# A change to a kernel

A Trainium2 kernel in Tile for eight cores. Each change is traced through the code before it is run; then its result is given, and at the end why.

## The inputs

From the reference program:

~~~python
kernel_name = 'mk_prb_d1_jaxref_r8_7fb352'
~~~

The reference program's inputs, by name, type and shape, before any split over the cores:

~~~text
L0_attn_x: bfloat16 [4, 1024, 128]
L0_attn_ln1_w: bfloat16 [128]
L0_attn_ln1_b: bfloat16 [128]
L0_attn_wqkv_w: bfloat16 [128, 384]
L0_attn_wg_w: bfloat16 [128, 128]
L0_attn_wo_w: bfloat16 [128, 128]
L0_attn_gn_w: bfloat16 [2]
L0_attn_gn_b: bfloat16 [2]
L0_attn_ln2_w: bfloat16 [128]
L0_attn_ln2_b: bfloat16 [128]
L0_attn_w1_w: bfloat16 [128, 128]
L0_attn_w1_b: bfloat16 [128]
L0_attn_w2_w: bfloat16 [128, 128]
L0_attn_w2_b: bfloat16 [128]
L0_ffn_Wfc_s: bfloat16 [128, 512]
L0_ffn_bfc_s: bfloat16 [512]
L0_ffn_Wproj_s: bfloat16 [512, 128]
L0_ffn_bproj_s: bfloat16 [128]
L0_ffn_Wr: bfloat16 [128, 8]
L0_ffn_Wfc: bfloat16 [8, 128, 512]
L0_ffn_bfc: bfloat16 [8, 512]
L0_ffn_Wproj: bfloat16 [8, 512, 128]
L0_ffn_bproj: bfloat16 [8, 128]
~~~

## The kernel

This version passes the check below.

~~~python
import numpy as np
import concourse.bass as bass
import concourse.tile as tile
from concourse import mybir
from concourse.libnrt import (
    PhysicalAddress,
    get_dma_mask_from_physical,
    logical_to_physical_core_id,
)
BF = mybir.dt.bfloat16
F32 = mybir.dt.float32
ALU = mybir.AluOpType
ACTF = mybir.ActivationFunctionType
P = 128
S = 1024
HALF = 512
NJ = 4
HD = 64
ROT = 32
EPS = 1e-5
NE = 8
def input_shard_spec():
    return {"L0_attn_x": (("core_a", "core_b"), "hbm", None)}
def _bf16(a):
    import ml_dtypes
    return np.ascontiguousarray(np.asarray(a, np.float32).astype(ml_dtypes.bfloat16))
def _tables():
    half = np.arange(0, ROT, 2, dtype=np.float64)
    inv = 1.0 / 10000.0 ** (half / ROT)
    t = np.arange(S, dtype=np.float64)
    fr = np.repeat(t[:, None] * inv, 2, axis=-1)
    sv = (half + 0.4 * ROT) / (1.4 * ROT)
    sc = sv[None, :] ** (((t - S // 2) / 512.0)[:, None])
    sc = np.concatenate([sc, sc], -1)
    cos, sin = np.cos(fr), np.sin(fr)
    sgn = np.where(np.arange(ROT) % 2 == 0, -1.0, 1.0)
    tab = np.zeros((2, P, 4, HALF), np.float64)
    for h in range(2):
        g = 1.0 - 2.0 ** (-5.0 - h)
        for w, (scale, dec) in enumerate(
            ((sc, g ** (t - HALF)), (1.0 / sc, g ** (HALF - t)))
        ):
            C = np.ones((S, HD))
            Sn = np.zeros((S, HD))
            C[:, :ROT] = cos * scale
            Sn[:, :ROT] = sin * scale * sgn
            C *= dec[:, None]
            Sn *= dec[:, None]
            for c in range(2):
                r = slice(c * HALF, (c + 1) * HALF)
                tab[c, h * HD : (h + 1) * HD, 2 * w] = C[r].T
                tab[c, h * HD : (h + 1) * HD, 2 * w + 1] = Sn[r].T
    bd = np.zeros((2, P, P))
    bd[1, :HD, :HD] = 1.0
    bd[1, HD:, HD:] = 1.0
    return np.concatenate([tab.reshape(2, P, 4 * HALF), bd], axis=2)
def _consts():
    ident = np.eye(P)
    tri = np.triu(np.ones((P, P)))
    return np.concatenate([ident, tri, np.ones((P, P))], 1)
def kernel(tc: tile.TileContext, ins: dict, outs: list) -> None:
    nc = tc.nc
    x = ins["L0_attn_x"]
    out = outs[0]
    A = lambda n: ins["L0_attn_" + n]
    M = lambda n: ins["L0_ffn_" + n]
    tab_d = nc.inline_tensor(_bf16(_tables()), name="rot_tab")
    con_d = nc.inline_tensor(_bf16(_consts()), name="con_tab")
    blk = np.zeros((P, P), np.float32)
    blk[:HD, :HD] = 1.0 / 256.0
    blk[HD:, HD:] = 1.0 / 256.0
    blk_d = nc.inline_tensor(blk, name="blk_tab")
    import contextlib
    with contextlib.ExitStack() as st:
        cp = st.enter_context(tc.tile_pool(name="cp", bufs=1))
        hp = st.enter_context(tc.tile_pool(name="hp", bufs=3))
        psf = st.enter_context(tc.psum_pool(name="psf", bufs=2))
        psp = st.enter_context(tc.psum_pool(name="psp", bufs=2))
        psa = st.enter_context(tc.psum_pool(name="psa", bufs=1))
        pst = st.enter_context(tc.psum_pool(name="pst", bufs=3))
        def T(shape, dt, name):
            return cp.tile(list(shape), dt, name=name)
        def at(shape, dt=F32):
            return pst.tile(list(shape), dt, name="at", tag="at")
        warm = T([P, HALF], BF, "warm")
        nc.vector.memset(warm[:], 0.0)
        xt = T([P, NJ, P], BF, "xt")
        nc.sync.dma_start(out=xt[:], in_=x[0].rearrange("(p j) d -> p j d", j=NJ))
        con = T([P, 3 * P], BF, "con")
        nc.scalar.dma_start(out=con[:], in_=con_d[:, :])
        ident = con[:, 0:P]
        tri = con[:, P : 2 * P]
        ones = con[:, 2 * P : 3 * P]
        def pcol(eng, ap, name):
            t = T([P, 1], BF, name)
            eng.dma_start(out=t[:], in_=ap.rearrange("(p o) -> p o", o=1))
            return t
        pid = nc.sync.partition_id()
        par = pid % 2
        wqkv = T([P, 3, 2, HD], BF, "wqkv")
        wq_v = A("wqkv_w").rearrange("p (h t d) -> p t h d", h=2, t=3)
        for h in range(2):
            nc.sync.dma_start(out=wqkv[:, :, h, :], in_=wq_v[:, :, h, :])
        wfs = T([P, 512], BF, "wfs")
        nc.scalar.dma_start(out=wfs[:], in_=M("Wfc_s")[:, :])
        bf_all = T([P, 9, 4], BF, "bf_all")
        nc.scalar.dma_start(out=bf_all[:, 8, :], in_=M("bfc_s").rearrange("(p c) -> p c", c=4))
        ln1w = pcol(nc.sync, A("ln1_w"), "ln1w")
        ln1b = pcol(nc.sync, A("ln1_b"), "ln1b")
        wr = T([P, NE], BF, "wr")
        nc.scalar.dma_start(out=wr[:], in_=M("Wr")[:, :])
        wps = T([P, 4, P], BF, "wps")
        nc.scalar.dma_start(out=wps[:], in_=M("Wproj_s").rearrange("(p c) d -> p c d", c=4))
        nc.scalar.dma_start(out=bf_all[:, 0:8, :], in_=M("bfc").rearrange("e (p c) -> p e c", c=4))
        tab = T([P, 4 * HALF + P], BF, "tab")
        nc.sync.dma_start(
            out=tab[:], in_=tab_d[bass.ds(par, 1), :, :].rearrange("a p f -> p (a f)")
        )
        wg = T([P, P], BF, "wg")
        nc.sync.dma_start(out=wg[:], in_=A("wg_w")[:, :])
        wf = T([P, NE, 512], BF, "wf")
        wp = T([P, NE, 4, P], BF, "wp")
        def load_experts(e0):
            nc.sync.dma_start(
                out=wf[:, e0 : e0 + 2, :], in_=M("Wfc")[e0 : e0 + 2].rearrange("e p f -> p e f")
            )
            nc.sync.dma_start(
                out=wp[:, e0 : e0 + 2, :, :].rearrange("p e c d -> p e (c d)"),
                in_=M("Wproj")[e0 : e0 + 2].rearrange("e (p c) d -> p e (c d)", c=4),
            )
        load_experts(0)
        gnw = T([P, 1], BF, "gnw")
        gnb = T([P, 1], BF, "gnb")
        for t, ap in ((gnw, A("gn_w")), (gnb, A("gn_b"))):
            for h in range(2):
                nc.sync.dma_start(
                    out=t[h * HD : (h + 1) * HD, :],
                    in_=ap[h : h + 1].partition_broadcast(HD),
                )
        wo = T([P, P], BF, "wo")
        nc.sync.dma_start(out=wo[:], in_=A("wo_w")[:, :])
        load_experts(2)
        blk_t = T([P, P], F32, "blk_t")
        nc.sync.dma_start(out=blk_t[:], in_=blk_d[:, :])
        load_experts(4)
        load_experts(6)
        w1 = T([P, P], BF, "w1")
        nc.sync.dma_start(out=w1[:], in_=A("w1_w")[:, :])
        ln2w = pcol(nc.sync, A("ln2_w"), "ln2w")
        ln2b = pcol(nc.sync, A("ln2_b"), "ln2b")
        w1b = pcol(nc.sync, A("w1_b"), "w1b")
        w2 = T([P, P], BF, "w2")
        nc.sync.dma_start(out=w2[:], in_=A("w2_w")[:, :])
        bo = T([10, P], BF, "bo")
        nc.sync.dma_start(out=bo[0:8, :], in_=M("bproj")[:, :])
        nc.sync.dma_start(out=bo[8:9, :], in_=M("bproj_s").rearrange("(o d) -> o d", o=1))
        nc.sync.dma_start(out=bo[9:10, :], in_=A("w2_b").rearrange("(o d) -> o d", o=1))
        s_snd = T([P, P], F32, "s_snd")
        s_rcv = T([P, P], F32, "s_rcv")
        g_snd = T([P, 2], F32, "g_snd")
        g_rcv = T([P, 2], F32, "g_rcv")
        fin = T([P, NJ, P], BF, "fin")
        gat = T([P, 8, NJ, P], BF, "gat")
        mhalf = T([P, NJ], F32, "mhalf")
        nc.gpsimd.memset(mhalf[:], -0.5)
        vz = T([P, NJ, 3, HD], BF, "vz")
        nc.vector.memset(vz[:, :, 1, :], 0.0)
        gT = T([10, HALF], BF, "gT")
        nc.vector.memset(gT[:], 1.0)
        cc = st.enter_context(
            tc.collective(
                replica_groups=[list(range(8))],
                shared_outs=[s_rcv[:], g_rcv[:], gat[:]],
                sems=4,
            )
        )
        def peer(arm, rank):
            base = arm.logical - arm.logical % 8
            src = int(arm) % 128
            dst = logical_to_physical_core_id(base + rank, arm.node_id_4, trn_type="TRN2")
            pa = PhysicalAddress.from_phys(dst, node_id=arm.node_id_4)
            return pa.pnc, pa.rid, get_dma_mask_from_physical(src, dst)
        def exchange(dst, src, sem):
            for arm in tc.SwitchCoreId([mybir.EngineType.Pool], n=128):
                pnc, rid, mask = peer(arm, (arm.logical % 8) ^ 1)
                cc.remote_dma(
                    dst, src, remote_sem=sem, pid=pnc, routing_id=rid, dma_engine_mask=mask
                )
                cc.wait_inc(sem, bin(mask).count("1"), acquire=[dst], expected_ns=1500)
        def ln_stats(src, name):
            st6 = T([P, NJ, 6], F32, name + "st")
            mv = T([P, NJ, 2], F32, name + "mv")
            for j in range(NJ):
                nc.vector.bn_stats(st6[:, j, :], src[:, j, :])
            for j in range(NJ):
                nc.vector.bn_aggr(mv[:, j, :], st6[:, j, :])
            return mv
        ET = mybir.EngineType
        st.enter_context(
            tc.manual_schedule(engines={ET.PE, ET.Activation, ET.DVE, ET.Pool})
        )
        V, G, ACT, PE = nc.vector, nc.gpsimd, nc.scalar, nc.tensor
        bc = lambda ap: ap.unsqueeze(2).broadcast_to([P, NJ, NE])
        jsl = lambda j: slice(j * P, (j + 1) * P)
        wps_t = at([P, HALF])
        for _ in range(7):
            PE.matmul(wps_t[:], lhsT=warm[:, 0:P], rhs=warm[:], start=True, stop=True)
        wact = T([P, 8], BF, "wact")
        ACT.activation(wact[:], warm[:, 0:8], ACTF.Gelu_apprx_tanh)
        mv = ln_stats(xt, "l1")
        mean, var = mv[:, :, 0], mv[:, :, 1]
        pw = T([P, 2, NJ], F32, "pw")
        rs = T([P, 2, NJ], F32, "rs")
        V.tensor_scalar(pw[:, 0, :], var, EPS, None, ALU.add)
        G.tensor_tensor(rs[:, 0, :], pw[:, 0, :], mhalf[:], ALU.pow)
        V.scalar_tensor_tensor(pw[:, 1, :], pw[:, 0, :], EPS, var, ALU.mult, ALU.add)
        G.tensor_tensor(rs[:, 1, :], pw[:, 1, :], mhalf[:], ALU.pow)
        ws = T([P, 2, 2, HD], BF, "ws")
        G.tensor_copy(ws[:, :, :, 0::2], wqkv[:, 0:2, :, 1::2])
        G.tensor_copy(ws[:, :, :, 1::2], wqkv[:, 0:2, :, 0::2])
        xTp = at([P, HALF], BF)
        for j in range(NJ):
            PE.transpose(xTp[:, jsl(j)], xt[:, j, :], ident)
        xT = T([P, HALF], BF, "xT")
        ACT.copy(xT[:], xTp[:])
        for _ in range(4):
            PE.matmul(wps_t[:], lhsT=warm[:, 0:P], rhs=warm[:], start=True, stop=True)
        xn = T([P, NJ, P], BF, "xn")
        h0 = T([P, NJ, P], BF, "h0")
        xnTp = at([P, HALF], BF)
        for j in range(NJ):
            V.tensor_scalar(
                xn[:, j, :], xt[:, j, :], mv[:, j, 0:1], rs[:, 0, j : j + 1], ALU.subtract, ALU.mult
            )
            PE.transpose(xnTp[:, jsl(j)], xn[:, j, :], ident)
        xnT = T([P, HALF], BF, "xnT")
        ACT.copy(xnT[:], xnTp[:])
        lp = at([P, 5, NE])
        for j in range(NJ):
            PE.matmul(lp[:, j, :], lhsT=xT[:, jsl(j)], rhs=wr[:], start=True, stop=True)
        PE.matmul(lp[:, 4, :], lhsT=ones, rhs=wr[:], start=True, stop=True)
        acc = psa.tile([P, NJ, P], F32, name="acc")
        units = [(e, c) for e in [8] + list(range(NE)) for c in range(4)]
        state = dict(k=0, macc=None, last=None)
        hid, prs = {}, {}
        gate = T([P, NJ, NE], F32, "gate")
        def finish_expert(e):
            tm = hp.tile([P, NJ, P], F32 if e == 0 else BF, name="tm", tag="tm" if e else "tm0")
            V.tensor_tensor(
                tm[:], prs[e][:], gate[:, :, e : e + 1].broadcast_to([P, NJ, P]), ALU.mult
            )
            if e == 0:
                state["macc"] = tm
            else:
                G.tensor_tensor(state["macc"][:], state["macc"][:], tm[:], ALU.add)
        def proj(k):
            e, c = units[k]
            if e == 8:
                dst, w, st_, sp_ = acc, wps, c == 0, False
            else:
                if c == 0:
                    prs[e] = psp.tile([P, NJ, P], F32, name="pr", tag="pr")
                dst, w, st_, sp_ = prs[e], wp[:, e], c == 0, c == 3
            for j in range(NJ):
                PE.matmul(
                    dst[:, j, :], lhsT=hid[k][:, jsl(j)], rhs=w[:, c, :],
                    start=st_ and j == 0, stop=sp_ and j == NJ - 1,
                )
            if e < NE - 1 and c == 3:
                finish_expert(e)
        def step(n=1):
            for _ in range(n):
                k = state["k"]
                if k >= len(units):
                    return
                state["k"] += 1
                e, c = units[k]
                f = psf.tile([P, HALF], F32, name="fc", tag="fc")
                lw = wfs[:, c::4] if e == 8 else wf[:, e, c::4]
                PE.matmul(f[:], lhsT=lw, rhs=xnT[:], start=True, stop=True)
                hid[k] = hp.tile([P, HALF], BF, name="hid", tag="hid")
                ACT.activation(hid[k][:], f[:], ACTF.Gelu_apprx_tanh, bias=bf_all[:, e, c : c + 1])
                if k >= 2:
                    proj(k - 2)
        lraw = T([P, 5, NE], F32, "lraw")
        lt = T([P, NJ, NE], F32, "lt")
        ld = T([P, NJ, NE], F32, "ld")
        L = T([P, NJ, NE], F32, "L")
        mx = T([P, NJ, 8], F32, "mx")
        ms = T([P, NJ], F32, "ms")
        dl = T([P, NJ, NE], F32, "dl")
        tg = T([P, NJ, NE], F32, "tg")
        mk = T([P, NJ, NE], F32, "mk")
        tg2 = T([P, NJ, NE], F32, "tg2")
        gbf = T([P, NJ, NE], BF, "gbf")
        step(1)
        hTp = at([P, HALF], BF)
        for j in range(NJ):
            V.tensor_scalar(
                h0[:, j, :], xt[:, j, :], mv[:, j, 0:1], rs[:, 1, j : j + 1], ALU.subtract, ALU.mult
            )
            PE.transpose(hTp[:, jsl(j)], h0[:, j, :], ident)
        V.tensor_copy(lraw[:], lp[:])
        V.tensor_tensor(lt[:], lraw[:, 4:5, :].broadcast_to([P, NJ, NE]), bc(mean), ALU.mult)
        hT = T([P, HALF], BF, "hT")
        V.tensor_scalar(
            hT[:].rearrange("d (p j) -> d j p", j=NJ),
            hTp[:].rearrange("d (j p) -> d j p", j=NJ),
            ln1w[:], ln1b[:], ALU.mult, ALU.add,
        )
        step(1)
        def qk_mm(t):
            a, b = at([P, HALF]), at([P, HALF])
            PE.matmul(a[:], lhsT=wqkv[:, t].rearrange("p h d -> p (h d)"), rhs=hT[:], start=True, stop=True)
            PE.matmul(b[:], lhsT=ws[:, t].rearrange("p h d -> p (h d)"), rhs=hT[:], start=True, stop=True)
            return a, b
        def rot(t, a, b):
            t1 = T([P, HALF], BF, f"t1_{t}")
            t2 = T([P, HALF], BF, f"t2_{t}")
            r = T([P, HALF], BF, f"rt_{t}")
            V.tensor_tensor(t1[:], a[:], tab[:, (2 * t) * HALF : (2 * t + 1) * HALF], ALU.mult)
            V.tensor_tensor(t2[:], b[:], tab[:, (2 * t + 1) * HALF : (2 * t + 2) * HALF], ALU.mult)
            V.tensor_tensor(r[:], t1[:], t2[:], ALU.add)
            return r
        ka, kb = qk_mm(1)
        V.tensor_tensor(ld[:], lraw[:, 0:NJ, :], lt[:], ALU.subtract)
        V.tensor_tensor(L[:], ld[:], bc(rs[:, 0, :]), ALU.mult)
        kT = rot(1, ka, kb)
        vp = at([P, NJ, 2, HD])
        for j in range(NJ):
            PE.matmul(
                vp[:, j].rearrange("p h d -> p (h d)"), lhsT=hT[:, jsl(j)],
                rhs=wqkv[:, 2].rearrange("p h d -> p (h d)"), start=True, stop=True,
            )
        ACT.copy(vz[:, :, 0::2, :], vp[:])
        step(1)
        qa, qb = qk_mm(0)
        step(1)
        ktp = at([P, NJ, P], BF)
        for j in range(NJ):
            PE.transpose(ktp[:, j, :], kT[:, jsl(j)], ident)
        kt = T([P, NJ, P], BF, "kt")
        ACT.copy(kt[:], ktp[:])
        qT = rot(0, qa, qb)
        for j in range(NJ):
            V.max(mx[:, j, :], L[:, j, :])
        V.tensor_tensor(ms[:], mx[:, :, 0], mx[:, :, 1], ALU.add)
        V.scalar_tensor_tensor(dl[:], L[:], 2.0, bc(ms[:]), ALU.mult, ALU.subtract)
        step(1)
        sp = at([P, NJ, P])
        for i in (3, 0, 1, 2):
            for j in range(i + 1):
                PE.matmul(
                    sp[:, i, :], lhsT=kt[:, j, :], rhs=vz[:, j, 0::2, :],
                    start=(j == 0), stop=(j == i),
                )
        V.tensor_copy(s_snd[:], sp[:, 3, :])
        exchange(s_rcv[:], s_snd[:], cc.sems[0])
        sm = T([P, 3, P], BF, "sm")
        V.memset(sm[:], 0.0)
        for h in range(2):
            hs = slice(h * HD, (h + 1) * HD)
            V.tensor_copy(sm[hs, :, hs], sp[hs, 0:3, hs])
        ACT.activation(tg[:], dl[:], ACTF.Tanh, scale=0.5)
        step(1)
        scs = [at([P, NJ, P]) for _ in range(2)]
        for i in range(NJ):
            for h in range(2):
                hs = slice(h * HD, (h + 1) * HD)
                PE.matmul(scs[h][:, i, :], lhsT=kT[hs, jsl(i)], rhs=qT[hs, jsl(i)], start=True, stop=True)
        Pm = T([P, 2, NJ, P], BF, "Pm")
        for h in range(2):
            V.tensor_tensor(Pm[:, h], scs[h][:], tri.unsqueeze(1).broadcast_to([P, NJ, P]), ALU.mult)
        V.tensor_tensor(mk[:], L[:], bc(mx[:, :, 1]), ALU.is_ge)
        V.tensor_scalar(tg2[:], tg[:], 0.5, 0.5, ALU.mult, ALU.add)
        step(1)
        gp = at([P, HALF])
        PE.matmul(gp[:], lhsT=wg[:], rhs=hT[:], start=True, stop=True)
        th = T([P, HALF], F32, "th")
        ACT.activation(th[:], gp[:], ACTF.Tanh, scale=0.5)
        gs = T([P, HALF], F32, "gs")
        ACT.copy(gs[:], gp[:])
        u = T([P, HALF], F32, "u")
        ACT.activation(u[:], th[:], ACTF.Square, scale=-1.0, bias=1.0)
        u4 = T([P, HALF], F32, "u4")
        G.tensor_scalar(u4[:], u[:], 4.0, None, ALU.add)
        s0 = T([P, P], BF, "s0")
        V.tensor_tensor(s0[:], s_rcv[:], tab[:, 4 * HALF : 4 * HALF + P], ALU.mult)
        V.tensor_tensor(gate[:], tg2[:], mk[:], ALU.mult)
        V.tensor_copy(gbf[:], gate[:])
        step(1)
        rp = at([P, HALF])
        vf = vz[:].rearrange("p j t d -> p j (t d)")
        for j in range(NJ):
            for h in range(2):
                PE.matmul(
                    rp[:, jsl(j)], lhsT=vf[:, j, h * HD : h * HD + P], rhs=Pm[:, h, j, :],
                    start=(h == 0 and j == 0), stop=False,
                )
            if j > 0:
                PE.matmul(rp[:, jsl(j)], lhsT=sm[:, j - 1, :], rhs=qT[:, jsl(j)], start=False, stop=False)
        step(1)
        PE.matmul(rp[:], lhsT=s0[:], rhs=qT[:], start=False, stop=True)
        gst = T([P, 6], F32, "gst")
        V.bn_stats(gst[:], rp[:])
        V.tensor_tensor(g_snd[:, 0:1], gst[:, 1:2], gst[:, 4:5], ALU.add)
        gq1 = T([P, 2], F32, "gq1")
        V.tensor_tensor(gq1[:], gst[:, 1:5:3], gst[:, 1:5:3], ALU.mult)
        gq2 = T([P, 2], F32, "gq2")
        V.scalar_tensor_tensor(gq2[:], gst[:, 2:6:3], 1.0 / 256.0, gq1[:], ALU.mult, ALU.add)
        V.tensor_tensor(g_snd[:, 1:2], gq2[:, 0:1], gq2[:, 1:2], ALU.add)
        step(1)
        gps = at([P, 2])
        PE.matmul(gps[:], lhsT=blk_t[:], rhs=g_snd[:], start=True, stop=False)
        step(1)
        exchange(g_rcv[:], g_snd[:], cc.sems[1])
        wob = T([P, P], BF, "wob")
        V.tensor_scalar(wob[:], wo[:], gnb[:], None, ALU.mult)
        wow = T([P, P], F32, "wow")
        V.tensor_scalar(wow[:], wo[:], gnw[:], None, ALU.mult)
        ru = T([P, HALF], F32, "ru")
        mt = T([P, HALF], F32, "mt")
        mish = T([P, HALF], BF, "mish")
        def mish_part(j):
            V.reciprocal(ru[:, jsl(j)], u4[:, jsl(j)])
            G.tensor_scalar(mt[:, jsl(j)], ru[:, jsl(j)], 8.0, -1.0, ALU.mult, ALU.add)
            G.tensor_tensor(mish[:, jsl(j)], mt[:, jsl(j)], gs[:, jsl(j)], ALU.mult)
        mish_part(0)
        step(2)
        PE.matmul(gps[:], lhsT=blk_t[:], rhs=g_rcv[:], start=False, stop=True)
        gg = T([P, 2], F32, "gg")
        V.tensor_copy(gg[:], gps[:])
        gm2 = T([P, 1], F32, "gm2")
        V.tensor_tensor(gm2[:], gg[:, 0:1], gg[:, 0:1], ALU.mult)
        gv = T([P, 1], F32, "gv")
        V.scalar_tensor_tensor(gv[:], gg[:, 1:2], EPS, gm2[:], ALU.add, ALU.subtract)
        grs = T([P, 1], F32, "grs")
        G.tensor_tensor(grs[:], gv[:], mhalf[:, 0:1], ALU.pow)
        mish_part(1)
        mish_part(2)
        step(2)
        mish_part(3)
        woa = T([P, P], BF, "woa")
        V.tensor_scalar(woa[:], wow[:], grs[:], None, ALU.mult)
        yT = T([P, HALF], BF, "yT")
        yp = at([P, NJ, P])
        for j in range(NJ):
            PE.matmul(yp[:, j, :], lhsT=ident, rhs=xn[:, j, :], start=(j == 0), stop=False)
        step(2)
        V.scalar_tensor_tensor(yT[:], rp[:], gg[:, 0:1], mish[:], ALU.subtract, ALU.mult)
        for j in range(NJ):
            PE.matmul(yp[:, j, :], lhsT=mish[:, j::NJ], rhs=wob[:], start=False, stop=False)
        step(1)
        for j in range(NJ):
            PE.matmul(yp[:, j, :], lhsT=yT[:, j::NJ], rhs=woa[:], start=False, stop=(j == NJ - 1))
        step(2)
        gTp = at([NE, HALF], BF)
        for j in range(NJ):
            PE.transpose(gTp[:, jsl(j)], gbf[:, j, :], ident)
        mv2 = ln_stats(yp, "l2")
        v2e = T([P, NJ], F32, "v2e")
        V.tensor_scalar(v2e[:], mv2[:, :, 1], EPS, None, ALU.add)
        r2 = T([P, NJ], F32, "r2")
        G.tensor_tensor(r2[:], v2e[:], mhalf[:], ALU.pow)
        y = T([P, NJ, P], F32, "y")
        V.tensor_copy(gT[0:NE, :], gTp[:])
        V.tensor_tensor(y[:], yp[:], xt[:], ALU.add)
        step(2)
        for j in range(NJ):
            PE.matmul(acc[:, j, :], lhsT=gT[:, jsl(j)], rhs=bo[:], start=False, stop=(j == NJ - 1))
        step(2)
        z0 = T([P, NJ, P], BF, "z0")
        zTp = at([P, HALF], BF)
        for j in range(NJ):
            V.tensor_scalar(
                z0[:, j, :], yp[:, j, :], mv2[:, j, 0:1], r2[:, j : j + 1], ALU.subtract, ALU.mult
            )
        G.tensor_tensor(y[:], state["macc"][:], y[:], ALU.add)
        state["macc"] = y
        step(2)
        for j in range(NJ):
            PE.transpose(zTp[:, jsl(j)], z0[:, j, :], ident)
        zT = T([P, HALF], BF, "zT")
        V.tensor_scalar(zT[:], zTp[:], ln2w[:], ln2b[:], ALU.mult, ALU.add)
        step(2)
        fp = at([P, HALF])
        PE.matmul(fp[:], lhsT=w1[:], rhs=zT[:], start=True, stop=True)
        step(36)
        ge = T([P, HALF], BF, "ge")
        ACT.activation(ge[:], fp[:], ACTF.Gelu, bias=w1b[:])
        proj(34)
        proj(35)
        accs = T([P, NJ, P], F32, "accs")
        V.tensor_tensor(accs[:], acc[:], state["macc"][:], ALU.add)
        base = T([P, NJ, P], F32, "base")
        for j in range(NJ):
            V.scalar_tensor_tensor(
                base[:, j, :], prs[7][:, j, :], gate[:, j, NE - 1 : NE], accs[:, j, :], ALU.mult, ALU.add
            )
        wo2 = at([P, NJ, P])
        for i in range(2):
            js = slice(2 * i, 2 * i + 2)
            for j in (2 * i, 2 * i + 1):
                PE.matmul(wo2[:, j, :], lhsT=ge[:, jsl(j)], rhs=w2[:], start=True, stop=True)
            V.tensor_tensor(fin[:, js, :], wo2[:, js, :], base[:, js, :], ALU.add)
        ov = out.rearrange("b s d -> (b s) d").rearrange("(r p j) d -> p r j d", r=8, j=NJ)
        for arm in tc.SwitchCoreId([mybir.EngineType.Pool, mybir.EngineType.SP], n=128):
            me = arm.logical % 8
            if me != 0:
                pnc, rid, mask = peer(arm, 0)
                for i in range(2):
                    js = slice(2 * i, 2 * i + 2)
                    cc.remote_dma(
                        gat[:, me, js, :], fin[:, js, :], remote_sem=cc.sems[2 + i],
                        pid=pnc, routing_id=rid, dma_engine_mask=mask,
                    )
            else:
                n = sum(bin(peer_mask(arm, r)).count("1") for r in range(1, 8))
                nc.sync.dma_start(out=ov[:, 0], in_=fin[:])
                for i in range(2):
                    js = slice(2 * i, 2 * i + 2)
                    cc.wait_inc(cc.sems[2 + i], n, acquire=[gat[:, :, js, :]], expected_ns=1500)
                    nc.sync.dma_start(out=ov[:, 1:8, js, :], in_=gat[:, 1:8, js, :])
def peer_mask(arm, rank):
    base = arm.logical - arm.logical % 8
    src = logical_to_physical_core_id(base + rank, arm.node_id_4, trn_type="TRN2")
    return get_dma_mask_from_physical(src, int(arm) % 128)
~~~

## The check

Each version is built for the chip and then run in the instruction-level simulator with its race detector on. The run must end, and the outputs must be finite and agree with the reference within bounds. A version can fail by a data race, a semaphore race, a deadlock, NaN or inf, wrong values, a read of memory that it has not written, or a refusal by the build. The simulator fills memory that was never written with NaN and refuses most reads of bytes that still belong to an earlier tile. Tile gives a tile its slot at its first write; tiles of one tag take their slots in the order in which the code first writes them, while other ready work may be reordered; a deadlock over slots is found when the kernel is built. The race detector takes semaphore waits and drains, with what follows from them, as order. Queue order serves between TensorE's matmuls and transposes, except in the row-tile case below; on another engine it does not order a compute instruction's write after an earlier compute instruction's read, whatever the distance. It also counts as data races, when nothing orders them, two engines on one PSUM bank and 32-partition quadrant, reads included; two matmuls from different row tiles of one tiling mode into one bank and quadrant; and two Pool instructions in which different Q7 cores both read or both write the same 16 partitions, the cores being counted from each operand's start partition. A wait on an engine's compute instruction covers its earlier compute instructions. Most reads of SBUF or PSUM bytes last written under another tensor's name are refused, padding included.

## Change 1, to the kernel above

~~~diff
--- before.py
+++ after.py
@@ -73,7 +73,7 @@
     import contextlib
     with contextlib.ExitStack() as st:
         cp = st.enter_context(tc.tile_pool(name="cp", bufs=1))
-        hp = st.enter_context(tc.tile_pool(name="hp", bufs=3))
+        hp = st.enter_context(tc.tile_pool(name="hp", bufs=4))
         psf = st.enter_context(tc.psum_pool(name="psf", bufs=2))
         psp = st.enter_context(tc.psum_pool(name="psp", bufs=2))
         psa = st.enter_context(tc.psum_pool(name="psa", bufs=1))
@@ -167,6 +167,8 @@
         nc.vector.memset(vz[:, :, 1, :], 0.0)
         gT = T([10, HALF], BF, "gT")
         nc.vector.memset(gT[:], 1.0)
+        sm = T([P, 3, P], BF, "sm")
+        nc.vector.memset(sm[:], 0.0)
         cc = st.enter_context(
             tc.collective(
                 replica_groups=[list(range(8))],
@@ -309,6 +311,9 @@
             ln1w[:], ln1b[:], ALU.mult, ALU.add,
         )
         step(1)
+        wps_2 = psp.tile([P, HALF], F32, name="pr", tag="pr")
+        for _ in range(2):
+            PE.matmul(wps_2[:], lhsT=warm[:, 0:P], rhs=warm[:], start=True, stop=True)
         def qk_mm(t):
             a, b = at([P, HALF]), at([P, HALF])
             PE.matmul(a[:], lhsT=wqkv[:, t].rearrange("p h d -> p (h d)"), rhs=hT[:], start=True, stop=True)
@@ -320,11 +325,12 @@
             r = T([P, HALF], BF, f"rt_{t}")
             V.tensor_tensor(t1[:], a[:], tab[:, (2 * t) * HALF : (2 * t + 1) * HALF], ALU.mult)
             V.tensor_tensor(t2[:], b[:], tab[:, (2 * t + 1) * HALF : (2 * t + 2) * HALF], ALU.mult)
+            if t == 1:
+                V.tensor_tensor(ld[:], lraw[:, 0:NJ, :], lt[:], ALU.subtract)
             V.tensor_tensor(r[:], t1[:], t2[:], ALU.add)
             return r
+        step(1)
         ka, kb = qk_mm(1)
-        V.tensor_tensor(ld[:], lraw[:, 0:NJ, :], lt[:], ALU.subtract)
-        V.tensor_tensor(L[:], ld[:], bc(rs[:, 0, :]), ALU.mult)
         kT = rot(1, ka, kb)
         vp = at([P, NJ, 2, HD])
         for j in range(NJ):
@@ -333,19 +339,21 @@
                 rhs=wqkv[:, 2].rearrange("p h d -> p (h d)"), start=True, stop=True,
             )
         ACT.copy(vz[:, :, 0::2, :], vp[:])
+        gp = psp.tile([P, HALF], F32, name="pr", tag="pr")
+        PE.matmul(gp[:], lhsT=wg[:], rhs=hT[:], start=True, stop=True)
         step(1)
         qa, qb = qk_mm(0)
+        qT = rot(0, qa, qb)
+        th = T([P, HALF], F32, "th")
+        ACT.activation(th[:], gp[:], ACTF.Tanh, scale=0.5)
         step(1)
         ktp = at([P, NJ, P], BF)
         for j in range(NJ):
             PE.transpose(ktp[:, j, :], kT[:, jsl(j)], ident)
         kt = T([P, NJ, P], BF, "kt")
         ACT.copy(kt[:], ktp[:])
-        qT = rot(0, qa, qb)
-        for j in range(NJ):
-            V.max(mx[:, j, :], L[:, j, :])
-        V.tensor_tensor(ms[:], mx[:, :, 0], mx[:, :, 1], ALU.add)
-        V.scalar_tensor_tensor(dl[:], L[:], 2.0, bc(ms[:]), ALU.mult, ALU.subtract)
+        gs = T([P, HALF], F32, "gs")
+        ACT.copy(gs[:], gp[:])
         step(1)
         sp = at([P, NJ, P])
         for i in (3, 0, 1, 2):
@@ -354,14 +362,10 @@
                     sp[:, i, :], lhsT=kt[:, j, :], rhs=vz[:, j, 0::2, :],
                     start=(j == 0), stop=(j == i),
                 )
+        u = T([P, HALF], F32, "u")
+        ACT.activation(u[:], th[:], ACTF.Square, scale=-1.0, bias=1.0)
         V.tensor_copy(s_snd[:], sp[:, 3, :])
         exchange(s_rcv[:], s_snd[:], cc.sems[0])
-        sm = T([P, 3, P], BF, "sm")
-        V.memset(sm[:], 0.0)
-        for h in range(2):
-            hs = slice(h * HD, (h + 1) * HD)
-            V.tensor_copy(sm[hs, :, hs], sp[hs, 0:3, hs])
-        ACT.activation(tg[:], dl[:], ACTF.Tanh, scale=0.5)
         step(1)
         scs = [at([P, NJ, P]) for _ in range(2)]
         for i in range(NJ):
@@ -370,25 +374,22 @@
                 PE.matmul(scs[h][:, i, :], lhsT=kT[hs, jsl(i)], rhs=qT[hs, jsl(i)], start=True, stop=True)
         Pm = T([P, 2, NJ, P], BF, "Pm")
         for h in range(2):
+            hs = slice(h * HD, (h + 1) * HD)
+            V.tensor_copy(sm[hs, :, hs], sp[hs, 0:3, hs])
+        V.tensor_tensor(L[:], ld[:], bc(rs[:, 0, :]), ALU.mult)
+        for h in range(2):
             V.tensor_tensor(Pm[:, h], scs[h][:], tri.unsqueeze(1).broadcast_to([P, NJ, P]), ALU.mult)
-        V.tensor_tensor(mk[:], L[:], bc(mx[:, :, 1]), ALU.is_ge)
-        V.tensor_scalar(tg2[:], tg[:], 0.5, 0.5, ALU.mult, ALU.add)
-        step(1)
-        gp = at([P, HALF])
-        PE.matmul(gp[:], lhsT=wg[:], rhs=hT[:], start=True, stop=True)
-        th = T([P, HALF], F32, "th")
-        ACT.activation(th[:], gp[:], ACTF.Tanh, scale=0.5)
-        gs = T([P, HALF], F32, "gs")
-        ACT.copy(gs[:], gp[:])
-        u = T([P, HALF], F32, "u")
-        ACT.activation(u[:], th[:], ACTF.Square, scale=-1.0, bias=1.0)
+        step(2)
+        for j in range(NJ):
+            V.max(mx[:, j, :], L[:, j, :])
         u4 = T([P, HALF], F32, "u4")
-        G.tensor_scalar(u4[:], u[:], 4.0, None, ALU.add)
+        V.tensor_scalar(u4[:], u[:], 4.0, None, ALU.add)
+        V.tensor_tensor(ms[:], mx[:, :, 0], mx[:, :, 1], ALU.add)
         s0 = T([P, P], BF, "s0")
         V.tensor_tensor(s0[:], s_rcv[:], tab[:, 4 * HALF : 4 * HALF + P], ALU.mult)
-        V.tensor_tensor(gate[:], tg2[:], mk[:], ALU.mult)
-        V.tensor_copy(gbf[:], gate[:])
-        step(1)
+        V.scalar_tensor_tensor(dl[:], L[:], 2.0, bc(ms[:]), ALU.mult, ALU.subtract)
+        ACT.activation(tg[:], dl[:], ACTF.Tanh, scale=0.5)
+        V.tensor_tensor(mk[:], L[:], bc(mx[:, :, 1]), ALU.is_ge)
         rp = at([P, HALF])
         vf = vz[:].rearrange("p j t d -> p j (t d)")
         for j in range(NJ):
@@ -399,34 +400,37 @@
                 )
             if j > 0:
                 PE.matmul(rp[:, jsl(j)], lhsT=sm[:, j - 1, :], rhs=qT[:, jsl(j)], start=False, stop=False)
-        step(1)
         PE.matmul(rp[:], lhsT=s0[:], rhs=qT[:], start=False, stop=True)
+        step(1)
         gst = T([P, 6], F32, "gst")
         V.bn_stats(gst[:], rp[:])
+        V.tensor_scalar(tg2[:], tg[:], 0.5, 0.5, ALU.mult, ALU.add)
         V.tensor_tensor(g_snd[:, 0:1], gst[:, 1:2], gst[:, 4:5], ALU.add)
         gq1 = T([P, 2], F32, "gq1")
         V.tensor_tensor(gq1[:], gst[:, 1:5:3], gst[:, 1:5:3], ALU.mult)
+        V.tensor_tensor(gate[:], tg2[:], mk[:], ALU.mult)
         gq2 = T([P, 2], F32, "gq2")
         V.scalar_tensor_tensor(gq2[:], gst[:, 2:6:3], 1.0 / 256.0, gq1[:], ALU.mult, ALU.add)
+        V.tensor_copy(gbf[:], gate[:])
         V.tensor_tensor(g_snd[:, 1:2], gq2[:, 0:1], gq2[:, 1:2], ALU.add)
-        step(1)
-        gps = at([P, 2])
-        PE.matmul(gps[:], lhsT=blk_t[:], rhs=g_snd[:], start=True, stop=False)
-        step(1)
         exchange(g_rcv[:], g_snd[:], cc.sems[1])
         wob = T([P, P], BF, "wob")
-        V.tensor_scalar(wob[:], wo[:], gnb[:], None, ALU.mult)
         wow = T([P, P], F32, "wow")
-        V.tensor_scalar(wow[:], wo[:], gnw[:], None, ALU.mult)
         ru = T([P, HALF], F32, "ru")
         mt = T([P, HALF], F32, "mt")
         mish = T([P, HALF], BF, "mish")
+        def recip_part(j):
+            V.reciprocal(ru[:, jsl(j)], u4[:, jsl(j)])
         def mish_part(j):
-            V.reciprocal(ru[:, jsl(j)], u4[:, jsl(j)])
             G.tensor_scalar(mt[:, jsl(j)], ru[:, jsl(j)], 8.0, -1.0, ALU.mult, ALU.add)
             G.tensor_tensor(mish[:, jsl(j)], mt[:, jsl(j)], gs[:, jsl(j)], ALU.mult)
-        mish_part(0)
+        step(1)
+        recip_part(0)
+        step(1)
+        recip_part(1)
         step(2)
+        gps = at([P, 2])
+        PE.matmul(gps[:], lhsT=blk_t[:], rhs=g_snd[:], start=True, stop=False)
         PE.matmul(gps[:], lhsT=blk_t[:], rhs=g_rcv[:], start=False, stop=True)
         gg = T([P, 2], F32, "gg")
         V.tensor_copy(gg[:], gps[:])
@@ -436,39 +440,42 @@
         V.scalar_tensor_tensor(gv[:], gg[:, 1:2], EPS, gm2[:], ALU.add, ALU.subtract)
         grs = T([P, 1], F32, "grs")
         G.tensor_tensor(grs[:], gv[:], mhalf[:, 0:1], ALU.pow)
+        mish_part(0)
         mish_part(1)
+        recip_part(2)
+        recip_part(3)
         mish_part(2)
-        step(2)
         mish_part(3)
+        V.tensor_scalar(wob[:], wo[:], gnb[:], None, ALU.mult)
+        V.tensor_scalar(wow[:], wo[:], gnw[:], None, ALU.mult)
         woa = T([P, P], BF, "woa")
         V.tensor_scalar(woa[:], wow[:], grs[:], None, ALU.mult)
         yT = T([P, HALF], BF, "yT")
         yp = at([P, NJ, P])
         for j in range(NJ):
             PE.matmul(yp[:, j, :], lhsT=ident, rhs=xn[:, j, :], start=(j == 0), stop=False)
+        step(3)
+        V.scalar_tensor_tensor(yT[:], rp[:], gg[:, 0:1], mish[:], ALU.subtract, ALU.mult)
         step(2)
-        V.scalar_tensor_tensor(yT[:], rp[:], gg[:, 0:1], mish[:], ALU.subtract, ALU.mult)
         for j in range(NJ):
             PE.matmul(yp[:, j, :], lhsT=mish[:, j::NJ], rhs=wob[:], start=False, stop=False)
-        step(1)
         for j in range(NJ):
             PE.matmul(yp[:, j, :], lhsT=yT[:, j::NJ], rhs=woa[:], start=False, stop=(j == NJ - 1))
-        step(2)
-        gTp = at([NE, HALF], BF)
-        for j in range(NJ):
-            PE.transpose(gTp[:, jsl(j)], gbf[:, j, :], ident)
         mv2 = ln_stats(yp, "l2")
         v2e = T([P, NJ], F32, "v2e")
         V.tensor_scalar(v2e[:], mv2[:, :, 1], EPS, None, ALU.add)
         r2 = T([P, NJ], F32, "r2")
         G.tensor_tensor(r2[:], v2e[:], mhalf[:], ALU.pow)
+        step(2)
+        gTp = at([NE, HALF], BF)
+        for j in range(NJ):
+            PE.transpose(gTp[:, jsl(j)], gbf[:, j, :], ident)
         y = T([P, NJ, P], F32, "y")
         V.tensor_copy(gT[0:NE, :], gTp[:])
         V.tensor_tensor(y[:], yp[:], xt[:], ALU.add)
         step(2)
         for j in range(NJ):
             PE.matmul(acc[:, j, :], lhsT=gT[:, jsl(j)], rhs=bo[:], start=False, stop=(j == NJ - 1))
-        step(2)
         z0 = T([P, NJ, P], BF, "z0")
         zTp = at([P, HALF], BF)
         for j in range(NJ):
@@ -477,7 +484,7 @@
             )
         G.tensor_tensor(y[:], state["macc"][:], y[:], ALU.add)
         state["macc"] = y
-        step(2)
+        step(3)
         for j in range(NJ):
             PE.transpose(zTp[:, jsl(j)], z0[:, j, :], ident)
         zT = T([P, HALF], BF, "zT")
~~~

### Trace

1. The diff, in order.
 - `hp` bufs 3 → 4: tags `hid`, `tm`, `tm0`.
 - `sm` and its memset move to setup; [128,3,128] bf16.
 - `wps_2`, a new tile of `psp` tag `pr`, with two warm matmuls.
 - `ld` moves inside `rot(1)`; `L` moves later; one `step(1)` is added before `qk_mm(1)`.
 - `gp` moves from `at` to tag `pr`, with its matmul before `qk_mm(0)`.
 - `rot(0)`, `th`, `gs` and `u` move earlier; `mx`, `ms`, `dl`, `tg`, `mk` move later.
 - The copies from `sp` into `sm` move behind the `scs` matmuls.
 - `step(1)` after `tg2` becomes `step(2)`; `u4` moves from Pool to Vector.
 - `tg2`, `gate`, `gbf` move behind `bn_stats(gst[:], rp[:])`; the `step(1)` after the old `gbf` goes; one `step(1)` moves behind the `s0` matmul.
 - `gps` is first written later; `mish_part` is split into `recip_part` and `mish_part`; `wob`, `wow` and later steps are shuffled; `gTp` moves behind `r2`.

2. `hp` at 4 slots. `hid` is 1 KiB, `tm` 1 KiB, `tm0` 2 KiB per partition, so growth is 4 KiB. The large constants (`wf` 8, `wp` 8, `gat` 8, `tab` 4.25 KiB) with the 1 to 2 KiB tiles stay far under 208 KiB. Each `hid[k]` lives from step k to `proj(k)`, at step k+2 for all but the last two, three tiles at most, so four slots suffice.

3. Does the moved `sm` memset leave a gap? It writes all of `sm[:]` under that name before the block copies `V.tensor_copy(sm[hs, :, hs], sp[hs, 0:3, hs])`. The off-diagonal blocks stay zero. Closed.

4. Do two extra tiles in tag `pr` (2 banks) jam? First writes: `wps_2`, `gp`, then `prs[0]`, `prs[1]`. `wps_2` has no reader and is free after its matmuls. `gp` is freed by `th` and `gs`, both on ScalarE. `prs[0]` is first written in `proj(4)` at step index 6, on the `wps_2` slot. `prs[1]` comes in `proj(8)` at index 10, after `gs`. No cycle.

5. Tag `at`, 3 banks, in first-write order from `ka`: `ka`, `kb`, `vp`, `qa`, `qb`, `ktp`, `sp`, `scs0`, `scs1`, `rp`, `gps`, `yp`, `gTp`, `zTp`, `fp`, `wo2`.
 - `qa`, `qb` take the banks of `ka`, `kb` after `t1_1`, `t2_1`, which precede them in the code.
 - `ktp` takes the bank of `vp` after `ACT.copy(vz...)`. `sp` takes the one freed by `t1_0`.
 - `scs0`, `scs1` need `qb` freed (`t2_0`) and `ktp` freed (`kt` copy); both come earlier. Live: `sp`, `scs0`, `scs1`, exactly 3.
 - `rp` needs `sp` freed by the `sm` copies, which wait for nothing later. `gps` and `yp` take the `scs` banks after `Pm`; `gTp` takes the one of `gps` after `gg`.
 So no slot deadlock shows.

6. `u4` on VectorE is SBUF to SBUF fp32 and legal. `gp` and `th` are read after their matmul under their own names. `ld` reads `lraw` and `lt`, written before `hT`; `L` reads `ld` after `rot(1)`. `mx` follows `L`, `dl` follows `ms`, `tg` follows `dl`, `mk` follows `mx`. All closed.

7. Is the step counter still in tune with `gate`? The fixed point is `finish_expert`, which reads it: `V.tensor_tensor(tm[:], prs[e][:], gate[:, :, e : e + 1].broadcast_to(...), ALU.mult)`. It is called from `proj` with `if e < NE - 1 and c == 3`. `units` is [8,8,8,8,0,0,0,0,1,...], so `proj(7)` is expert 0, c = 3. `step` calls `proj(k - 2)`, so index k = 9, the tenth step, calls `finish_expert(0)`.

8. Steps in the version before: k0 ahead of `hTp`; k1 after `hT`; k2 after `vz`; k3 after `qb`; k4 after `dl`; k5 after the exchange; k6 after `tg2`; k7 after `gbf`; k8 before the `s0` matmul; k9 after `g_snd[:, 1:2]`. There `gate` is written between k6 and k7, so k9 reads it written.

9. Steps in the version after:
 - k0 ahead of `hTp`; k1 after `hT`.
 - k2, the added one, before `qk_mm(1)`.
 - k3 after the `gp` matmul; k4 after `th`; k5 after `gs`.
 - k6 after `exchange(s_rcv[:], ...)`.
 - k7, k8 from `step(2)` after `Pm`.
 - then `mx`, `u4`, `ms`, `s0`, `dl`, `tg`, `mk`, the `rp` matmuls and the `s0` matmul.
 - k9 from the `step(1)` that now follows the `s0` matmul.
 At k9, `proj(7)` runs and `finish_expert(0)` emits the VectorE product with `gate[:, :, 0:1]`.

10. Who has written `gate` by then? It is allocated as `gate = T([P, NJ, NE], F32, "gate")`, with no memset. The only write is `V.tensor_tensor(gate[:], tg2[:], mk[:], ALU.mult)`. In the new text that comes after `bn_stats(gst...)`, `tg2`, `g_snd[:, 0:1]` and `gq1`, all behind k9. Even `tg2` is unwritten at k9.

11. Could scheduling put the write first? `tc.manual_schedule` names DVE, so VectorE keeps the code's order, and dependencies run from earlier to later instructions: a read placed before a write gives write-after-read, never the reverse. The read at k9 therefore has no writer on any schedule. Pool name `cp` has one slot per name, so no other tile's write fills it under the name `gate`.

12. Remaining places. The `gps` pair with `start=True` then `start=False` now sits together, with `g_rcv` awaited. `mish_part(0)` and `(1)` follow `recip_part(0)` and `(1)`; parts 2 and 3 likewise. `wob` and `woa` are written before the `yp` matmuls that read them. `macc` reaches `y` through Pool adds in order. Later `finish_expert` calls come after `gate` is written.

13. Weighing. Slots, banks and other moved reads close. One fault stands and is certain: the tenth step is reached before `gate` exists, because one step was added early and `gate` moved down. The tile's first use is a read of bytes never written. The forecast is a refusal as an unwritten read; NaN spreading into `tm` would be the only other form.

Verdict before the run: it reads memory that it has not written, or goes out of bounds (chance of passing: 3 in 100).

### Result

The version read memory that it had not written, or went out of bounds.

~~~text
concourse.bass_interp.WorkerFailure: Worker process crashed during simulation: 5 (exit code 1), 6 (exit code 1)
Worker 5 raised RuntimeError: Attempt to read data for sbuf tensor gate_253 (id: 50) accessed memory that's uninitialized
(The other workers' errors are in this exception's `raised`, and on stderr.)
~~~

## Trying a fix

Steps 7 to 11 of the trace hold. The message's `gate_253` (id 50) is the `gate` tile, and workers 5 and 6 crashed. The tenth `step` has to follow the write of `gate`. Moving that one call down keeps the added early step and Vector order.

~~~diff
--- before.py
+++ after.py
@@ -402,5 +402,4 @@
                 PE.matmul(rp[:, jsl(j)], lhsT=sm[:, j - 1, :], rhs=qT[:, jsl(j)], start=False, stop=False)
         PE.matmul(rp[:], lhsT=s0[:], rhs=qT[:], start=False, stop=True)
-        step(1)
         gst = T([P, 6], F32, "gst")
         V.bn_stats(gst[:], rp[:])
@@ -414,4 +413,5 @@
         V.tensor_copy(gbf[:], gate[:])
         V.tensor_tensor(g_snd[:, 1:2], gq2[:, 0:1], gq2[:, 1:2], ALU.add)
+        step(1)
         exchange(g_rcv[:], g_snd[:], cc.sems[1])
         wob = T([P, P], BF, "wob")
~~~

Index 9 now comes after `gate`, `gbf` and both columns of `g_snd`, so `finish_expert(0)` reads written bytes. The step count is unchanged. In tag `pr`, `prs[1]` is still first written at index 10 on the slot of `gp`, and `prs[2]` at 14 after the product of `prs[0]`. The order of tag `at` does not change. The remaining risk is a second fault hidden behind the unwritten read; the recount of slots and later reads shows none. Chance of passing: 91 in 100.

The patched version passed the check.

The pass confirms that the late write of `gate` was the fault and that the check finds no second one behind it; the patched version was not run on a chip. The patch cures it. Directly behind the write of `gate` would also do. "The tenth `step` has to follow" is too wide: only its expert 0 product does. The orders of TensorE and ScalarE stay unchanged. The claim that moving the call keeps "Vector order" is false: the product moves from ahead of `bn_stats` to behind the write of `g_snd[:, 1:2]`.

## Why change 1 failed

The rule that decides comes from the code and the check: a read placed before the only write has nothing to wait for. Reader and writer are both on VectorE, whose code order the manual schedule appears to keep. Before the change, `gate` was written ahead of the eighth step, so the tenth read it written. A chip would be harmed too: the product would use whatever bytes the buffer held, and the expert's term would be wrong (not run).

The trace in hindsight. The forecast was right. Steps 7 to 11 decided it, and they hold.

Step 11 leans on how the manual schedule orders VectorE, which no printed line defines; the result agrees with it. The patched version passed with the order of first writes of steps 4 and 5 unchanged, so that order gives no slot deadlock.

To carry over. When a change adds or moves calls of a counter-driven emitter such as `step()`, recount which call emits each consumer, and compare that place with the first write of every buffer the consumer reads.
